# A change to a kernel

A Trainium2 kernel in raw Bass for eight cores. Each change is traced through the code before it is run; then its result is given, and at the end why.

## The inputs

From the reference program:

~~~python
kernel_name = 'mk_seq_preln_d1_jaxref_2048_846929'
def setup_inputs(seed: int = 0):
    np.random.seed(seed)
    _w = jnp.asarray
    def _L0_attn_setup():
        import jax, jax.numpy as jnp
        import numpy as np
        B, T, D, S = (4, 4096, 2048, 2048)
        EPS = 1e-05
        def _rmsnorm(x, w, eps):
            var = jnp.mean(jnp.square(x), axis=-1, keepdims=True)
            return x * jax.lax.rsqrt(var + eps) * w
        def _linear_scan(f, z):
            def step(h, fz):
                f_t, z_t = fz
                h = f_t * h + z_t
                return (h, h)
            h0 = jnp.zeros((f.shape[0], f.shape[2]), dtype=f.dtype)
            fT = jnp.swapaxes(f, 0, 1)
            zT = jnp.swapaxes(z, 0, 1)
            _, hs = jax.lax.scan(step, h0, (fT, zT))
            return jnp.swapaxes(hs, 0, 1)
        key = jax.random.key(seed)
        ks = jax.random.split(key, 10)
        sd = 1.0 / np.sqrt(D)
        ss = 1.0 / np.sqrt(S)
        return {'x': jax.random.normal(ks[0], (B, T, D), dtype=jnp.float32), 'rms_w': jnp.ones((D,), dtype=jnp.float32), 'Wf_w': jax.random.uniform(ks[1], (S, D), minval=-sd, maxval=sd, dtype=jnp.float32), 'Wf_b': jax.random.uniform(ks[2], (S,), minval=-sd, maxval=sd, dtype=jnp.float32), 'Wzg_w': jax.random.uniform(ks[3], (S, D), minval=-sd, maxval=sd, dtype=jnp.float32), 'Wz_w': jax.random.uniform(ks[4], (S, D), minval=-sd, maxval=sd, dtype=jnp.float32), 'Wga_w': jax.random.uniform(ks[5], (S, D), minval=-sd, maxval=sd, dtype=jnp.float32), 'Wgb_w': jax.random.uniform(ks[6], (S, D), minval=-sd, maxval=sd, dtype=jnp.float32), 'Wout_w': jax.random.uniform(ks[7], (D, S), minval=-ss, maxval=ss, dtype=jnp.float32), 'Wout_b': jax.random.uniform(ks[8], (D,), minval=-ss, maxval=ss, dtype=jnp.float32)}
    _L0_attn_in = _L0_attn_setup()
    def _L0_ffn_setup():
        import jax, jax.numpy as jnp
        import numpy as np
        TOPK = 2
        key = jax.random.key(seed)
        ks = jax.random.split(key, 6)
        B, T, H, S, r, ad = (2, 4096, 2048, 32, 16, 32)
        h = jax.random.normal(ks[0], (B, T, H), dtype=jnp.float32)
        Wr = jax.random.normal(ks[1], (S, H), dtype=jnp.float32) * 0.02
        U = jax.random.normal(ks[2], (S, H, r), dtype=jnp.float32) * 0.02
        V = jax.random.normal(ks[3], (S, r, H), dtype=jnp.float32) * 0.02
        attr = jax.random.normal(ks[4], (S, ad), dtype=jnp.float32) * 0.02
        Wa = jax.random.normal(ks[5], (1, ad), dtype=jnp.float32) * 0.02
        return {'h': h, 'Wr': Wr, 'U': U, 'V': V, 'attr': attr, 'Wa': Wa}
    _L0_ffn_in = _L0_ffn_setup()
    _d = {
        "L0_attn_x": _L0_attn_in["x"],
        "L0_attn_rms_w": _L0_attn_in["rms_w"],
        "L0_attn_Wf_w": _L0_attn_in["Wf_w"],
        "L0_attn_Wf_b": _L0_attn_in["Wf_b"],
        "L0_attn_Wzg_w": _L0_attn_in["Wzg_w"],
        "L0_attn_Wz_w": _L0_attn_in["Wz_w"],
        "L0_attn_Wga_w": _L0_attn_in["Wga_w"],
        "L0_attn_Wgb_w": _L0_attn_in["Wgb_w"],
        "L0_attn_Wout_w": _L0_attn_in["Wout_w"],
        "L0_attn_Wout_b": _L0_attn_in["Wout_b"],
        "L0_ffn_Wr": _L0_ffn_in["Wr"],
        "L0_ffn_U": _L0_ffn_in["U"],
        "L0_ffn_V": _L0_ffn_in["V"],
        "L0_ffn_attr": _L0_ffn_in["attr"],
        "L0_ffn_Wa": _L0_ffn_in["Wa"],
    }
    _x0 = _d["L0_attn_x"]
    _d["L0_attn_x"] = jax.random.normal(jax.random.fold_in(jax.random.key(seed), 1), (8, 2048, 2048), dtype=_x0.dtype)
    del _x0
    return _d
~~~

## The kernel

This version passes the check below. Parts that the changes do not touch are left out, as marked.

~~~python
import numpy as np
from contextlib import ExitStack
import concourse.bass as bass
import concourse.mybir as mybir
from concourse.bass_utils import run_bass_kernel_spmd
F32 = mybir.dt.float32
BF16 = mybir.dt.bfloat16
AF = mybir.ActivationFunctionType
ALU = mybir.AluOpType
AX = mybir.AxisListType
EPS = 1e-5
D = T = S = 2048
NE, R, AD = 32, 16, 32
KD = 16
NC = 16
NJ = 8
H = 512
GA, GB, ZG, Z, F = range(5)
A11, S3, A12, A22, S1, S2, S4 = range(7)
B11, T4, B21, B22, T1, T2, T3 = range(7)
BANK_A, BANK_D, BANK_B, BANK_C = range(4)
PRODUCTS = (("P1", A11, B11, BANK_A), ("P6", S2, T2, BANK_D), ("P7", S3, T3, BANK_B),
            ("P5", S1, T1, BANK_C), ("P2", A12, B21, BANK_A), ("P4", A22, T4, BANK_B),
            ("P3", S4, B22, BANK_C))
BANK_OF = {"11": BANK_A, "22": BANK_D, "21": BANK_B, "12": BANK_C}
STEPS = [(p, b, sc) for p, b in ((GA, 0), (GB, 0), (GA, 1), (GB, 1), (ZG, 0), (ZG, 1), (Z, 0), (Z, 1), (F, 0), (F, 1))
         for sc in range(2)]
NS = len(STEPS)
GROUPS = [(0, p, 1) for p in range(5)]
GROUPS += [(j, p, i) for j in range(1, NJ)
           for p, i in ((GA, 0), (GA, 1), (GB, 0), (GB, 1), (ZG, 0), (ZG, 1), (Z, 0), (F, 0), (Z, 1), (F, 1))]
NG = len(GROUPS)
WHEN = {key: g for g, key in enumerate(GROUPS)}
SET_OF = [5 + g if j == 0 else 5 * j + 5 + p for g, (j, p, i) in enumerate(GROUPS)]
NSET = SET_OF[-1] + 1
FIRST = {m: SET_OF.index(m) for m in range(5, NSET)}
LAST = {m: NG - 1 - SET_OF[::-1].index(m) for m in range(5, NSET)}
SUMS_IN = {FIRST[m] - (1 if m <= 10 or m % 5 == F else 2): m for m in range(6, NSET)}
def v_bank(c, n):
    return n if c >= NC - 3 else (4, 5, 6, 4)[n]
def step_bank(h):
    return 2 * ((h // 2) % 2) + h % 2
def base_of(g):
    return 4 * ((g + 1) % 2)
def quarter(step):
    return str(step[1] + 1) + str(step[2] + 1)
TR_BEHIND = {1: (4,), 3: (5, 6, 7), 5: (8,), 6: (9,), 7: (10,), 8: (11,), 10: (12,), 11: (13,), 13: (14,), 14: (15,)}
STATS_IN = {4: 9, 5: 10, 6: 11, 7: 12, 8: 13, 9: 14, 10: 15}
def tr_bank(c):
    return (4, 6, 0, 2)[c] if c < 4 else 4 + 2 * (c % 2)
QUARTERS = (B11, B21, T4, B22)
WEIGHTS_BEHIND = (3, 4, 7)
class Signal:
    def __init__(self, sem, known, step=1):
        self.sem, self.known, self.step = sem, known, step
        self.n = 0
        self.table = {}
    def mark(self, *key):
        self.n += self.step
        self.table[key] = self.n
        return self.step
    def at(self, *key):
        return self.known[key] if self.known else self.step
def build_program():
    return emit_program(emit_program({})[1])[0]
def emit_program(tables):
    nc = bass.Bass("TRN2", target_bir_lowering=False)
    x_h = nc.dram_tensor("x", [T, D], F32, kind="ExternalInput")
    wp_h = nc.dram_tensor("wp", [5 * NJ * 128, 4096], F32, kind="ExternalInput")
    wo_h = nc.dram_tensor("wo", [4 * 128, KD * 512], F32, kind="ExternalInput")
    u_h = nc.dram_tensor("u", [128, KD * 512], F32, kind="ExternalInput")
    v_h = nc.dram_tensor("v", [128, 4 * D], F32, kind="ExternalInput")
    wr_h = nc.dram_tensor("wr", [128, KD * NE], F32, kind="ExternalInput")
    rmsfb_h = nc.dram_tensor("rmsfb", [128, 2 * KD], F32, kind="ExternalInput")
    woutb_h = nc.dram_tensor("woutb", [1, D], F32, kind="ExternalInput")
    attwa_h = nc.dram_tensor("attwa", [AD, NE + 128], F32, kind="ExternalInput")
    id_h = nc.dram_tensor("idm", [128, 128], F32, kind="ExternalInput")
    out_h = nc.dram_tensor("out", [T, D], F32, kind="ExternalOutput")
    wob_h = nc.dram_tensor("wob", [4 * 128, KD * 512], BF16, kind="Internal")
    ub_h = nc.dram_tensor("ub", [128, KD * 512], BF16, kind="Internal")
    vb_h = nc.dram_tensor("vb", [128, 4 * D], BF16, kind="Internal")
    gs_h = nc.dram_tensor("gs", [8 * 128, 14 * 256], BF16, kind="Internal")
    es = ExitStack()
    E = es.enter_context
    aop = E(nc.sbuf_tensor("aop", [128, 2 * 7 * 8 * H], BF16))
    wset = E(nc.sbuf_tensor("wset", [128, 3 * 7 * 1024], BF16))
    cu = E(nc.sbuf_tensor("cu", [128, 6 * H], F32))
    sg = E(nc.sbuf_tensor("sg", [128, 2 * 2 * 1024], BF16))
    og = E(nc.sbuf_tensor("og", [128, 2 * 2 * 1024], BF16))
    zb = E(nc.sbuf_tensor("zb", [128, 2 * 2 * 1024], BF16))
    fh = E(nc.sbuf_tensor("fh", [128, 4 * 1024], BF16))
    idbf = E(nc.sbuf_tensor("idbf", [128, 128], BF16))
    rmsfb = E(nc.sbuf_tensor("rmsfb_s", [128, 2 * KD], F32))
    wr_sb = E(nc.sbuf_tensor("wr_sb", [128, KD * NE], BF16))
    attwa = E(nc.sbuf_tensor("attwa_s", [AD, NE + 128], F32))
    bout3 = E(nc.sbuf_tensor("bout3", [128, 512], F32))
    awb = E(nc.sbuf_tensor("awb", [128, NE], F32))
    s0 = E(nc.sbuf_tensor("s0", [128, 2], BF16))
    stats = E(nc.sbuf_tensor("stats", [128, 2 * 24], F32))
    lnp = E(nc.sbuf_tensor("lnp", [128, NC * 12], F32))
    l2 = E(nc.sbuf_tensor("l2", [128, 2 * 8], F32))
    rt = E(nc.sbuf_tensor("rt", [128, 2 * 16], F32))
    top8 = E(nc.sbuf_tensor("top8", [128, 2 * 8], F32))
    zap = E(nc.sbuf_tensor("zap", [128, 2 * NE], F32))
    msk = E(nc.sbuf_tensor("msk", [128, 2 * NE], F32))
    pexp = E(nc.sbuf_tensor("pexp", [128, 2 * NE], F32))
    g0 = E(nc.sbuf_tensor("g0", [128, 2 * NE], F32))
    junk = E(nc.sbuf_tensor("junk", [128, 2 * NE], F32))
    ps = [E(nc.psum_tensor(f"ps{i}", [128, 512], F32)) for i in range(8)]
    rmsw, wfb = rmsfb[:, 0:KD], rmsfb[:, KD:2 * KD]
    def a_op(i, op):
        return aop[:, (i * 7 + op) * 8 * H:(i * 7 + op + 1) * 8 * H]
    def w_op(m, op):
        return wset[:, ((m % 3) * 7 + op) * 1024:((m % 3) * 7 + op + 1) * 1024]
    def c_u(g, k):
        return cu[:, ((g % 2) * 3 + k) * H:((g % 2) * 3 + k + 1) * H]
    def block_of(buf, i, q):
        off = (i * 2 + int(q[1]) - 1) * 1024 + (int(q[0]) - 1) * H
        return buf[:, off:off + H]
    def state_of(buf, i, b):
        return buf[:, (i * 2 + b) * 1024:(i * 2 + b + 1) * 1024]
    def fb_of(q):
        off = (int(q[1]) - 1) * 1024 + (int(q[0]) - 1) * H
        return fh[:, off:off + H]
    xin0 = [a_op(i, op).bitcast(F32) for i in range(2) for op in (S1, S2, S4)]
    xn0 = [sg[:, 2048:4096], og[:, 2048:4096], zb[:, 2048:4096]]
    wstage = [a_op(1, op).bitcast(F32) for op in (A11, A12, S3, A22)] + [cu[:, 0:2048], fh[:].bitcast(F32)]
    aop0 = aop[:, 0:7 * 8 * H]
# ... lines 129 to 145 left out
    def signal(name, step=1):
        signals[name] = Signal(E(nc.semaphore(name)), tables.get(name, {}), step)
        return signals[name]
    rms_ld = signal("rms_ld", 16)
    att_ld = signal("att_ld", 16)
    idbf_ld = signal("idbf_ld", 16)
    wr_ld = signal("wr_ld", 16)
    x_ld = [signal(f"x_ld{b}", 16) for b in range(6)]
    st_ld = [signal(f"st_ld{b}", 16) for b in range(6)]
    w_ld = [signal(f"w_ld{s}", 16) for s in range(3)]
    cast_st = signal("cast_st", 16)
    g_st = [signal(f"g_st{b}", 16) for b in range(4)]
    wo_ld = [signal(f"wo_ld{n}", 16) for n in range(4)]
    uv_ld = [signal(f"uv_ld{n}", 16) for n in range(2)]
    b_ld = signal("b_ld", 16)
    g_ld = [signal(f"g_ld{b}", 16) for b in range(2)]
    x2_ld = [signal(f"x2_ld{b}", 16) for b in range(2)]
    h2t_ld = [signal(f"h2t_ld{b}", 16) for b in range(2)]
    gut_ld = [signal(f"gut_ld{b}", 16) for b in range(2)]
    out_st = [signal(f"out_st{b}", 16) for b in range(4)]
    pe_aw = signal("pe_aw")
    pe_tr = signal("pe_tr")
    pe_prod = signal("pe_prod")
    pe_wout = signal("pe_wout")
    pe_h2t = signal("pe_h2t")
    pe_route = signal("pe_route")
    pe_v = signal("pe_v")
    pool_xn = signal("pool_xn")
    pool_w = signal("pool_w")
    act_aw = signal("act_aw")
    act_ln = signal("act_ln")
    act_ev = signal("act_ev")
    act_c1 = signal("act_c1")
    act_gate = signal("act_gate")
    act_bias = signal("act_bias")
    act_ln2 = signal("act_ln2")
    act_route = signal("act_route")
    dve_init = signal("dve_init")
    dve_ln = signal("dve_ln")
    dve_ev = signal("dve_ev")
    dve_ssum = signal("dve_ssum")
    dve_tsum = signal("dve_tsum")
    dve_u = signal("dve_u")
    dve_gate = signal("dve_gate")
    dve_x1 = signal("dve_x1")
    dve_ln2 = signal("dve_ln2")
    dve_route = signal("dve_route")
    dve_out = signal("dve_out")
    def pool_program(e):
        def load_w(m):
            if m in (3, 4, 5, 6, 7):
                e.wait_ge(pe_prod.sem, pe_prod.at("step", m - 3, 1, 1))
            elif m >= 8:
                e.wait_ge(pe_prod.sem, pe_prod.at(LAST[m - 3], "P3"))
            n = m if m < 5 else m - 5
            e.dma_start(out=wset[:, (m % 3) * 7168:(m % 3) * 7168 + 4096],
                        in_=wp_h[n * 128:(n + 1) * 128, :]).then_inc(w_ld[m % 3].sem, w_ld[m % 3].mark(m))
        def xn_of(c):
            w = lnp[:, c * 12:(c + 1) * 12]
            e.wait_ge(x_ld[c % 6].sem, x_ld[c % 6].at(c))
            e.wait_ge(act_ln.sem, act_ln.at("shift", c))
            if c >= 3:
                e.wait_ge(pe_tr.sem, pe_tr.at(c - 3))
            e.tensor_scalar(xn0[c % 3], xin0[c % 6], w[:, 7:8], w[:, 10:11], ALU.mult, ALU.add
                            ).then_inc(pool_xn.sem, pool_xn.mark(c))
        def cast_w(m, q):
            half = QUARTERS[q] // 2
            e.wait_ge(st_ld[2 * m + half].sem, st_ld[2 * m + half].at(m, half))
            e.tensor_copy(w_op(m, QUARTERS[q]), wstage[2 * m + half][:, (QUARTERS[q] % 2) * 1024:(QUARTERS[q] % 2 + 1) * 1024]
                          ).then_inc(pool_w.sem, pool_w.mark(m, q))
        e.dma_start(out=idbf[:], in_=id_h[:, :]).then_inc(idbf_ld.sem, idbf_ld.mark("all"))
        for c in range(NC):
            xn_of(c)
            if c in WEIGHTS_BEHIND:
                for q in range(4):
                    cast_w(WEIGHTS_BEHIND.index(c), q)
            if c in (11, 13):
                load_w(c // 2 - 2)
        for m in range(5, NSET):
            load_w(m)
            if m == 8:
                e.dma_start(out=wr_sb[:], in_=wr_h[:, :]).then_inc(wr_ld.sem, wr_ld.mark("all"))
            if 12 <= m < 28 and m % 4 == 0:
                q = (m - 12) // 4
                e.dma_start(out=wob_h[q * 128:(q + 1) * 128, :], in_=wo_h[q * 128:(q + 1) * 128, :]
                            ).then_inc(cast_st.sem, cast_st.mark("wo", q))
            if m == 28:
                e.dma_start(out=ub_h[:, :], in_=u_h[:, :]).then_inc(cast_st.sem, cast_st.mark("u"))
            if m == 32:
                e.dma_start(out=vb_h[:, :], in_=v_h[:, :]).then_inc(cast_st.sem, cast_st.mark("all"))
    def sync_program(e):
        def load_x(c):
            if c >= 6:
                e.wait_ge(pool_xn.sem, pool_xn.at(c - 6))
            e.dma_start(out=xin0[c % 6], in_=x_h[c * 128:(c + 1) * 128, :]
                        ).then_inc(x_ld[c % 6].sem, x_ld[c % 6].mark(c))
        for c in range(NC):
            load_x(c)
            if c in WEIGHTS_BEHIND:
                m = WEIGHTS_BEHIND.index(c)
                for half in range(2):
                    e.dma_start(out=wstage[2 * m + half], in_=wp_h[m * 128:(m + 1) * 128, half * 2048:(half + 1) * 2048]
                                ).then_inc(st_ld[2 * m + half].sem, st_ld[2 * m + half].mark(m, half))
        gs_v = gs_h.ap().rearrange("(q p) (k t) -> p q k t", p=128, t=256)
        for j in range(NJ - 1):
            for i in range(2):
                for b in range(2):
                    e.wait_ge(dve_gate.sem, dve_gate.at(j, i, "gated", b))
                    e.dma_start(out=gs_v[:, 4 * i:4 * i + 4, 2 * j + b, :],
                                in_=state_of(og, i, b).rearrange("p (q t) -> p q t", q=4)
                                ).then_inc(g_st[2 * i + b].sem, g_st[2 * i + b].mark(j))
        for b in range(2):
            e.wait_ge(g_st[b].sem, g_st[b].at(NJ - 2))
        e.wait_ge(pe_prod.sem, pe_prod.at(LAST[NSET - 3], "P3"))
        load_g(e, 0)
        e.dma_start(out=wset[:, 3584:6656].bitcast(F32), in_=woutb_h[:, 0:1536].to_broadcast([128, 1536])
                    ).then_inc(b_ld.sem, b_ld.mark("012"))
        e.dma_start(out=bout[3], in_=woutb_h[:, 1536:2048].to_broadcast([128, 512])
                    ).then_inc(b_ld.sem, b_ld.mark("all"))
        e.wait_ge(pe_prod.sem, pe_prod.at(LAST[NSET - 2], "P3"))
        load_x2(e, 0)
        e.wait_ge(pe_prod.sem, pe_prod.at(NG - 1, "P3"))
        e.dma_start(out=wo_sb[3], in_=wob_h[384:512, :]).then_inc(wo_ld[3].sem, wo_ld[3].mark("all"))
# ... lines 269 to 272 left out
        def h2t_dma(c):
            e.wait_ge(act_ln2.sem, act_ln2.at("h2", c))
            e.wait_ge(dve_ln2.sem, dve_ln2.at("h2", c))
            if c >= 2:
                e.wait_ge(pe_route.sem, pe_route.at(c - 2, "hu"))
            e.dma_start_transpose(out=h2t[c % 2].rearrange("p (k t) -> p k t", k=KD), in_=h2[c % 2]
                                  ).then_inc(h2t_ld[c % 2].sem, h2t_ld[c % 2].mark(c))
        def gut_dma(c):
            e.wait_ge(dve_route.sem, dve_route.at(c, "gu"))
            if c >= 2:
                e.wait_ge(pe_v.sem, pe_v.at(c - 2, 3))
            e.dma_start_transpose(out=gut[c % 2].rearrange("p (k t) -> p k t", k=4), in_=gu[c % 2]
                                  ).then_inc(gut_ld[c % 2].sem, gut_ld[c % 2].mark(c))
# ... lines 286 to 311 left out
    def load_x2(e, c):
        e.dma_start(out=xin2[c % 2], in_=x_h[c * 128:(c + 1) * 128, :]
                    ).then_inc(x2_ld[c % 2].sem, x2_ld[c % 2].mark(c))
    def load_g(e, q):
        e.dma_start(out=gin[q % 2], in_=gs_h[q * 128:(q + 1) * 128, :]
                    ).then_inc(g_ld[q % 2].sem, g_ld[q % 2].mark(q))
    def store_out(e, c):
        e.wait_ge(dve_out.sem, dve_out.at(c, 3))
        e.dma_start(out=out_h[c * 128:(c + 1) * 128, :], in_=x1[c % 4]
                    ).then_inc(out_st[c % 4].sem, out_st[c % 4].mark(c))
    def wait_evac(e, c):
        e.wait_ge(dve_ev.sem, dve_ev.at(c))
        e.wait_ge(act_ev.sem, act_ev.at(c, KD - 1))
    def tensor_program(e):
        def transpose_x(c):
            e.wait_ge(pool_xn.sem, pool_xn.at(c))
            if c >= 4:
                wait_evac(e, c - 2 if c >= 6 else c - 4)
            for k in range(KD):
                ins = e.transpose(psb[tr_bank(c) + k // 8][:, (k % 8) * 128:(k % 8 + 1) * 128],
                                  xn0[c % 3][:, k * 128:(k + 1) * 128], idbf[:])
            ins.then_inc(pe_tr.sem, pe_tr.mark(c))
        def step(h):
# ... lines 335 to 353 left out
        def product(g, name, op, wop, bank):
            j, p, i = GROUPS[g]
            m = SET_OF[g]
            out = ps[base_of(g) + bank][:]
            for kk in range(8):
                ins = e.matmul(out, w_op(m, wop)[:, kk * 128:(kk + 1) * 128],
                               a_op(i, op)[:, kk * H:(kk + 1) * H],
                               start=(kk == 0 and name in ("P1", "P6", "P7", "P5")), stop=(kk == 7),
                               skip_group_check=True)
            ins.then_inc(pe_prod.sem, pe_prod.mark(g, name))
        def free(j, p, i, q):
            if p in (GA, ZG, F):
                e.wait_ge(act_gate.sem, act_gate.at(j, p, i, q))
            else:
                e.wait_ge(dve_gate.sem, dve_gate.at(j, p, i, q))
        def bank_free(g, q):
            if g == 1:
                h = NS - 4 + BANK_OF[q]
                free(0, STEPS[h][0], 0, quarter(STEPS[h]))
            elif g >= 2:
                free(*GROUPS[g - 2], q)
        def keep_busy(n, bank):
            for k in range(n):
                e.matmul(ps[bank][:, 0:128], idbf[:], idbf[:], start=True, stop=True)
# ... lines 378 to 435 left out
        def transpose_gu(c):
            e.wait_ge(dve_route.sem, dve_route.at(c, "gu"))
            for k in range(4):
                ins = e.transpose(gut_ps[:, k * 128:(k + 1) * 128], gu[c % 2][:, k * 128:(k + 1) * 128], idbf[:])
            ins.then_inc(pe_route.sem, pe_route.mark(c, "gut"))
# ... lines 441 to 457 left out
        def transpose_h2(c):
            e.wait_ge(act_ln2.sem, act_ln2.at("h2", c))
            e.wait_ge(dve_ln2.sem, dve_ln2.at("h2", c))
            e.wait_ge(dve_out.sem, dve_out.at(NC - 4, 3))
            for k in range(KD):
                ins = e.transpose(psb[4 + k // 8][:, (k % 8) * 128:(k % 8 + 1) * 128],
                                  h2[c % 2][:, k * 128:(k + 1) * 128], idbf[:])
            ins.then_inc(pe_h2t.sem, pe_h2t.mark(c))
# ... lines 466 to 481 left out
                e.wait_ge(dve_out.sem, dve_out.at(c - 1, 2))
            for k in range(KD):
                ins = e.matmul(ps[6][:], ht[:, k * 128:(k + 1) * 128], u_sb[:, k * 512:(k + 1) * 512],
                               start=(k == 0), stop=(k == KD - 1))
            ins.then_inc(pe_route.sem, pe_route.mark(c, "hu"))
        for c in range(NC - 1):
            wout(e, c, 0)
            wout(e, c, 1)
            wout(e, c, 2)
            wout(e, c, 3)
            if c == 2:
                e.wait_ge(uv_ld[1].sem, uv_ld[1].at("all"))
            if c >= 2:
                v_of(c - 2, range(4))
            if c == 1:
                e.wait_ge(uv_ld[0].sem, uv_ld[0].at("all"))
            if c >= 1:
                scores_and_u(c - 1)
        wout(e, NC - 1, 0)
        wout(e, NC - 1, 1)
        transpose_h2(NC - 2)
        transpose_gu(NC - 3)
        wout(e, NC - 1, 2)
        wout(e, NC - 1, 3)
        scores_and_u(NC - 2)
        v_of(NC - 3, range(4))
        transpose_h2(NC - 1)
        transpose_gu(NC - 2)
        v_of(NC - 2, range(1))
        scores_and_u(NC - 1)
        v_of(NC - 2, range(1, 3))
        transpose_gu(NC - 1)
        v_of(NC - 2, range(3, 4))
        v_of(NC - 1, range(4))
    def wout(e, c, n):
        if c == 0:
            e.wait_ge(wo_ld[n].sem, wo_ld[n].at("all"))
        if c % 2 == 0 and n == 0:
            e.wait_ge(g_ld[(c // 2) % 2].sem, g_ld[(c // 2) % 2].at(c // 2))
        e.wait_ge(act_bias.sem, act_bias.at(c, n))
        gt = gin[(c // 2) % 2]
        for k in range(KD):
            if k == KD - 2 and n == 0 and c in (0, 8):
                e.wait_ge(dve_gate.sem, dve_gate.at(NJ - 1, c // 8, "gated", 1))
            if k < KD - 2:
                tokens = gt[:, k * 256 + (c % 2) * 128:k * 256 + (c % 2 + 1) * 128]
            else:
                tokens = state_of(og, c // 8, k - KD + 2)[:, (c % 8) * 128:(c % 8 + 1) * 128]
            ins = e.matmul(ps[n][:], tokens,
                           wo_sb[n][:, k * 512:(k + 1) * 512], start=False, stop=(k == KD - 1),
                           skip_group_check=True)
        ins.then_inc(pe_wout.sem, pe_wout.mark(c, n))
    def scalar_program(e):
        def scale_of(c):
            w = lnp[:, c * 12:(c + 1) * 12]
            e.wait_ge(dve_ln.sem, dve_ln.at("stat", c))
            e.activation(w[:, 4:6], w[:, 2:4], AF.Ln).then_inc(act_ln.sem, act_ln.mark("ln", c))
            e.wait_ge(act_ln.sem, act_ln.at("ln", c))
            e.activation(w[:, 6:8], w[:, 4:6], AF.Exp, scale=-0.5).then_inc(act_ln.sem, act_ln.mark("rs", c))
            e.wait_ge(act_ln.sem, act_ln.at("rs", c))
            e.activation(w[:, 9:11], w[:, 6:8], AF.Identity, scale=w[:, 11:12]
                         ).then_inc(act_ln.sem, act_ln.mark("shift", c))
        def evac_of(c):
            i, half, t0 = c // 8, (c // 4) % 2, (c % 4) * 128
            e.wait_ge(pe_tr.sem, pe_tr.at(c))
            for k in range(8, KD):
                dst = a_op(i, (A11, A12, S3, A22)[2 * half + k // 8])
                e.activation(dst[:, (k % 8) * H + t0:(k % 8) * H + t0 + 128],
                             psb[tr_bank(c) + k // 8][:, (k % 8) * 128:(k % 8 + 1) * 128], AF.Identity,
                             scale=rmsw[:, k:k + 1]).then_inc(act_ev.sem, act_ev.mark(c, k))
        def bias_of(c, n):
            if c > 0:
                e.wait_ge(dve_x1.sem, dve_x1.at(c - 1, n))
            e.activation(ps[n][:], bout[n], AF.Identity,
                         bias=lnp[:, c * 12 + 9:c * 12 + 10]).then_inc(act_bias.sem, act_bias.mark(c, n))
        def gate_of(j, p, i, q, bank):
            if p == F:
                blk = 2 * j + int(q[1]) - 1
                if (j, i) != (0, 0):
                    jp, ip = (j, 0) if i else (j - 1, 1)
                    e.wait_ge(dve_gate.sem, dve_gate.at(jp, ip, "scan", int(q[1]) - 1))
                e.activation(fb_of(q), bank[:], AF.Sigmoid, bias=wfb[:, blk:blk + 1]
                             ).then_inc(act_gate.sem, act_gate.mark(j, p, i, q))
                return
            if p == ZG:
                e.wait_ge(dve_gate.sem, dve_gate.at(j, GB, i, q))
            elif j > 0:
                e.wait_ge(dve_gate.sem, dve_gate.at(j - 1, Z, i, q))
            elif i == 1:
                e.wait_ge(pe_tr.sem, pe_tr.at(NC - 1))
            e.activation(block_of(sg, i, q), bank[:], AF.Silu if p == GA else AF.Sigmoid
                         ).then_inc(act_gate.sem, act_gate.mark(j, p, i, q))
        def group_gate(g, q):
            if q == "11":
                e.wait_ge(pe_prod.sem, pe_prod.at(g, "P2"))
            else:
                e.wait_ge(dve_u.sem, dve_u.at(g, q))
            gate_of(*GROUPS[g], q, ps[base_of(g) + BANK_OF[q]])
        e.dma_start(out=rmsfb[:], in_=rmsfb_h[:, :]).then_inc(rms_ld.sem, rms_ld.mark("all"))
        e.dma_start(out=attwa[:], in_=attwa_h[:, :]).then_inc(att_ld.sem, att_ld.mark("all"))
        e.wait_ge(dve_init.sem, dve_init.at("junk"))
        e.activation(junk[:, 1:2], junk[:, 0:1], AF.Exp)
        scale_of(0)
        scale_of(1)
        e.wait_ge(rms_ld.sem, rms_ld.at("all"))
        evac_of(0)
        scale_of(2)
        scale_of(3)
        evac_of(1)
        evac_of(2)
        evac_of(3)
        scale_of(4)
        def step_gates(h):
            for k in (h - 1, h):
                p, b, sc = STEPS[k]
                e.wait_ge(pe_prod.sem, pe_prod.at("step", p, b, sc))
                gate_of(0, p, 0, quarter(STEPS[k]), ps[step_bank(k)])
        step_gates(1)
        scale_of(5)
        evac_of(4)
        scale_of(6)
        scale_of(7)
        evac_of(5)
        evac_of(6)
        evac_of(7)
        scale_of(8)
        for h in range(4, NS):
            if h in STATS_IN:
                scale_of(STATS_IN[h])
            for c in TR_BEHIND.get(h, ()):
                evac_of(c)
            if STEPS[h][2] == 1 and STEPS[h][0] in (GA, ZG, F):
                step_gates(h)
        e.wait_ge(pe_aw.sem, pe_aw.at("all"))
        e.activation(awb[:], ps[7][:, 0:NE], AF.Sigmoid).then_inc(act_aw.sem, act_aw.mark("all"))
        for g in range(NG):
            gates = GROUPS[g][1] in (GA, ZG, F)
            e.wait_ge(pe_prod.sem, pe_prod.at(g, "P1"))
            if g >= 2:
                e.wait_ge(dve_u.sem, dve_u.at(g - 2, "u2"))
            e.activation(c_u(g, 0), ps[base_of(g) + BANK_A][:], AF.Identity).then_inc(act_c1.sem, act_c1.mark(g))
            if g == NG - 2:
                for n in range(3):
                    if n == 0:
                        e.wait_ge(cast_st.sem, cast_st.at("all"))
                        e.wait_ge(pe_prod.sem, pe_prod.at(NG - 3, "P3"))
                    e.dma_start(out=wo_sb[n], in_=wob_h[n * 128:(n + 1) * 128, :]
                                ).then_inc(wo_ld[n].sem, wo_ld[n].mark("all"))
            if gates:
                group_gate(g, "22")
                group_gate(g, "11")
                if g == NG - 1:
                    e.wait_ge(b_ld.sem, b_ld.at("all"))
                    for q in ("22", "11", "21", "12"):
                        e.wait_ge(dve_gate.sem, dve_gate.at(NJ - 1, Z, 1, q))
                    for n in range(4):
                        bias_of(0, n)
                group_gate(g, "21")
                group_gate(g, "12")
        def h2_of(c):
            w = l2[:, (c % 2) * 8:(c % 2 + 1) * 8]
            e.wait_ge(dve_ln2.sem, dve_ln2.at("stat", c))
            e.activation(w[:, 3:4], w[:, 2:3], AF.Ln).then_inc(act_ln2.sem, act_ln2.mark("ln", c))
            e.wait_ge(act_ln2.sem, act_ln2.at("ln", c))
            e.activation(w[:, 4:5], w[:, 3:4], AF.Exp, scale=-0.5).then_inc(act_ln2.sem, act_ln2.mark("rs", c))
            e.wait_ge(act_ln2.sem, act_ln2.at("rs", c))
            e.activation(w[:, 5:6], w[:, 6:7], AF.Identity, scale=w[:, 4:5]
                         ).then_inc(act_ln2.sem, act_ln2.mark("shift", c))
            e.wait_ge(act_ln2.sem, act_ln2.at("shift", c))
            if c >= 2:
                e.wait_ge(h2t_ld[c % 2].sem, h2t_ld[c % 2].at(c - 2))
            e.activation(h2[c % 2][:, 0:1024], x1[c % 4][:, 0:1024], AF.Identity,
                         bias=w[:, 5:6], scale=w[:, 4:5]).then_inc(act_ln2.sem, act_ln2.mark("h2", c))
        def gut_of(c):
            e.wait_ge(pe_route.sem, pe_route.at(c, "gut"))
            if c >= 2:
                e.wait_ge(pe_v.sem, pe_v.at(c - 2, 3))
            e.activation(gut[c % 2], gut_ps, AF.Identity).then_inc(act_route.sem, act_route.mark(c, "gut"))
        def h2t_of(c):
            e.wait_ge(pe_h2t.sem, pe_h2t.at(c))
            if c >= 2:
                e.wait_ge(pe_route.sem, pe_route.at(c - 2, "hu"))
            e.activation(h2t[c % 2][:, 1024:2048], psb[5], AF.Identity
                         ).then_inc(act_ln2.sem, act_ln2.mark("h2t", c))
        def exp_of(c):
            r = rt[:, (c % 2) * 16:(c % 2 + 1) * 16]
            e.wait_ge(dve_route.sem, dve_route.at(c, "msk"))
            e.activation(pexp[:, (c % 2) * NE:(c % 2 + 1) * NE], sc_ps, AF.Exp,
                         bias=r[:, 0:1], accum_out=r[:, 1:2]).then_inc(act_route.sem, act_route.mark(c, "exp"))
        for c in range(NC - 1):
            if c >= 1:
                bias_of(c, 3)
            bias_of(c + 1, 0)
            bias_of(c + 1, 1)
            bias_of(c + 1, 2)
            h2_of(c)
            if c >= 1:
                exp_of(c - 1)
        bias_of(NC - 1, 3)
        h2t_of(NC - 2)
        gut_of(NC - 3)
        h2_of(NC - 1)
        exp_of(NC - 2)
        h2t_of(NC - 1)
        gut_of(NC - 2)
        exp_of(NC - 1)
        gut_of(NC - 1)
    def vector_program(e):
        def stats_of(c):
            w = lnp[:, c * 12:(c + 1) * 12]
            st = stats[:, (c % 2) * 24:(c % 2 + 1) * 24]
            x = xin0[c % 6]
            e.wait_ge(x_ld[c % 6].sem, x_ld[c % 6].at(c))
            for q in range(4):
                e.bn_stats(st[:, 6 * q:6 * q + 6], x[:, q * 512:(q + 1) * 512]
                           ).then_inc(dve_ln.sem, dve_ln.mark("bns", c, q))
            e.wait_ge(dve_ln.sem, dve_ln.n)
            e.bn_aggr(w[:, 0:2], st).then_inc(dve_ln.sem, dve_ln.mark("aggr", c))
            e.wait_ge(dve_ln.sem, dve_ln.n)
            e.tensor_scalar(w[:, 3:4], w[:, 1:2], 1.0 + EPS, EPS * EPS, ALU.mult, ALU.add
                            ).then_inc(dve_ln.sem, dve_ln.mark("var", c))
            e.tensor_scalar_add(w[:, 2:3], w[:, 1:2], EPS).then_inc(dve_ln.sem, dve_ln.mark("var1", c))
            e.tensor_scalar_mul(w[:, 11:12], w[:, 0:1], -1.0).then_inc(dve_ln.sem, dve_ln.mark("stat", c))
        def evac_of(c):
            i, half, t0 = c // 8, (c // 4) % 2, (c % 4) * 128
            dst = a_op(i, S3 if half else A11).rearrange("p (k t) -> p k t", k=8)[:, :, t0:t0 + 128]
            e.wait_ge(pe_tr.sem, pe_tr.at(c))
            e.tensor_tensor(dst, psb[tr_bank(c)].rearrange("p (k t) -> p k t", k=8),
                            rmsw[:, 0:8].rearrange("p (k o) -> p k o", o=1).to_broadcast([128, 8, 128]),
                            ALU.mult).then_inc(dve_ev.sem, dve_ev.mark(c))
        def s_sums_12(i):
            wait_evac(e, 8 * i + 6)
            wait_evac(e, 8 * i + 7)
            e.wait_ge(pool_xn.sem, pool_xn.at(NC - 1))
            e.tensor_tensor(a_op(i, S1), a_op(i, S3), a_op(i, A22), ALU.add
                            ).then_inc(dve_ssum.sem, dve_ssum.mark(i, "S1"))
            e.wait_ge(dve_ssum.sem, dve_ssum.n)
            e.tensor_tensor(a_op(i, S2), a_op(i, S1), a_op(i, A11), ALU.subtract
                            ).then_inc(dve_ssum.sem, dve_ssum.mark(i, "S2"))
            e.wait_ge(dve_ssum.sem, dve_ssum.n)
        def s_sums_34(i):
            if i == 0:
                e.wait_ge(pe_prod.sem, pe_prod.at("step", F, 1, 1))
            e.tensor_tensor(a_op(i, S3), a_op(i, A11), a_op(i, S3), ALU.subtract
                            ).then_inc(dve_ssum.sem, dve_ssum.mark(i, "S3"))
            e.tensor_tensor(a_op(i, S4), a_op(i, A12), a_op(i, S2), ALU.subtract
                            ).then_inc(dve_ssum.sem, dve_ssum.mark(i, "S4"))
        def t_sums(m):
            e.wait_ge(w_ld[m % 3].sem, w_ld[m % 3].at(m))
            e.tensor_tensor(w_op(m, T1), w_op(m, T4), w_op(m, B11), ALU.subtract).then_inc(dve_tsum.sem, dve_tsum.mark(m, "T1"))
            e.tensor_tensor(w_op(m, T3), w_op(m, B22), w_op(m, T4), ALU.subtract).then_inc(dve_tsum.sem, dve_tsum.mark(m, "T3"))
            e.wait_ge(dve_tsum.sem, dve_tsum.n)
            e.tensor_tensor(w_op(m, T2), w_op(m, B22), w_op(m, T1), ALU.subtract).then_inc(dve_tsum.sem, dve_tsum.mark(m, "T2"))
            e.wait_ge(dve_tsum.sem, dve_tsum.n)
            e.tensor_tensor(w_op(m, T4), w_op(m, B21), w_op(m, T2), ALU.subtract).then_inc(dve_tsum.sem, dve_tsum.mark(m, "T4"))
        def gate_of(j, p, i, q, bank):
            if j == 0 and i == 1:
                e.wait_ge(pe_tr.sem, pe_tr.at(NC - 1))
            if p == GB:
                e.wait_ge(act_gate.sem, act_gate.at(j, GA, i, q))
                if j > 0:
                    e.wait_ge(g_st[2 * i + int(q[1]) - 1].sem, g_st[2 * i + int(q[1]) - 1].at(j - 1))
                dst = block_of(og, i, q)
            else:
                e.wait_ge(act_gate.sem, act_gate.at(j, ZG, i, q))
                dst = block_of(zb, i, q)
            e.tensor_tensor(dst, bank[:], block_of(sg, i, q), ALU.mult
                            ).then_inc(dve_gate.sem, dve_gate.mark(j, p, i, q))
        def group_gate(g, q):
            if q == "11":
                e.wait_ge(pe_prod.sem, pe_prod.at(g, "P2"))
            else:
                e.wait_ge(dve_u.sem, dve_u.at(g, q))
            gate_of(*GROUPS[g], q, ps[base_of(g) + BANK_OF[q]])
        def scan(j, i, b):
            e.wait_ge(act_gate.sem, act_gate.at(j, F, i, "2" + str(b + 1)))
            e.wait_ge(act_gate.sem, act_gate.at(j, F, i, "1" + str(b + 1)))
            e.wait_ge(dve_gate.sem, dve_gate.n)
            e.tensor_tensor_scan(fh[:, (2 + b) * 1024:(3 + b) * 1024], fh[:, b * 1024:(b + 1) * 1024],
                                 state_of(zb, i, b), s0[:, b:b + 1] if i else 0.0, ALU.mult, ALU.add
                                 ).then_inc(dve_gate.sem, dve_gate.mark(j, i, "scan", b))
        def gated(j, i, b):
            e.wait_ge(dve_gate.sem, dve_gate.at(j, i, "scan", b))
            hb = fh[:, (2 + b) * 1024:(3 + b) * 1024]
            if i == 0:
                e.tensor_copy(s0[:, b:b + 1], hb[:, 1023:1024]).then_inc(dve_gate.sem, dve_gate.mark(j, i, "state", b))
            e.tensor_tensor(state_of(og, i, b), state_of(og, i, b), hb, ALU.mult
                            ).then_inc(dve_gate.sem, dve_gate.mark(j, i, "gated", b))
        e.memset(junk[:], 0.0).then_inc(dve_init.sem, dve_init.mark("junk"))
        for c in range(4):
            stats_of(c)
        e.wait_ge(rms_ld.sem, rms_ld.at("all"))
        for c in range(4):
            evac_of(c)
        stats_of(4)
        stats_of(5)
        stats_of(6)
        evac_of(4)
        stats_of(7)
        evac_of(5)
        evac_of(6)
        evac_of(7)
        def step_gate(h):
            p, b, sc = STEPS[h]
            e.wait_ge(pe_prod.sem, pe_prod.at("step", p, b, sc))
            gate_of(0, p, 0, quarter(STEPS[h]), ps[step_bank(h)])
        step_gate(2)
        step_gate(3)
        stats_of(8)
        for h in range(4, NS):
            if h in STATS_IN:
                stats_of(STATS_IN[h])
            if STEPS[h][0] in (GB, Z):
                step_gate(h)
            for c in TR_BEHIND.get(h, ()):
                evac_of(c)
            if h == 14:
                s_sums_12(1)
                s_sums_34(1)
            if h == 15:
                t_sums(5)
                s_sums_12(0)
        scan(0, 0, 0)
        for g in range(NG):
            j, p, i = GROUPS[g]
            base = base_of(g)
            bank_b, bank_c, bank_d = ps[base + BANK_B], ps[base + BANK_C], ps[base + BANK_D]
            c1, u2, u3 = c_u(g, 0), c_u(g, 1), c_u(g, 2)
            jp, pp, ip = GROUPS[g - 1] if g > 0 else (0, F, 0)
            after = pp == F
            e.wait_ge(pe_prod.sem, pe_prod.at(g, "P6"))
            e.wait_ge(act_c1.sem, act_c1.at(g))
            e.tensor_tensor(u2, bank_d[:], c1, ALU.add).then_inc(dve_u.sem, dve_u.mark(g, "u2"))
            e.wait_ge(pe_prod.sem, pe_prod.at(g, "P7"))
            e.wait_ge(dve_u.sem, dve_u.at(g, "u2"))
            e.tensor_tensor(u3, bank_b[:], u2, ALU.add).then_inc(dve_u.sem, dve_u.mark(g, "u3"))
            e.wait_ge(pe_prod.sem, pe_prod.at(g, "P5"))
            e.wait_ge(dve_u.sem, dve_u.at(g, "u3"))
            e.tensor_tensor(bank_d[:], bank_c[:], u3, ALU.add).then_inc(dve_u.sem, dve_u.mark(g, "22"))
            if after:
                scan(jp, ip, 1)
            if p in (GB, Z):
                group_gate(g, "22")
                group_gate(g, "11")
            if g in SUMS_IN:
                t_sums(SUMS_IN[g])
            e.wait_ge(pe_prod.sem, pe_prod.at(g, "P4"))
            e.tensor_tensor(bank_b[:], bank_b[:], u2, ALU.add).then_inc(dve_u.sem, dve_u.mark(g, "21"))
            if p in (GB, Z):
                group_gate(g, "21")
            if after:
                gated(jp, ip, 0)
            e.wait_ge(pe_prod.sem, pe_prod.at(g, "P3"))
            e.tensor_tensor(bank_c[:], bank_c[:], u2, ALU.add).then_inc(dve_u.sem, dve_u.mark(g, "12"))
            if p in (GB, Z):
                group_gate(g, "12")
            if after:
                gated(jp, ip, 1)
            if g == 2:
                s_sums_34(0)
            if p == F:
                scan(j, i, 0)
        lnp3 = lnp[:].rearrange("p (c w) -> p c w", w=12)
        e.tensor_scalar_add(lnp3[:, :, 8:9], lnp3[:, :, 6:7], 1.0).then_inc(dve_ln.sem, dve_ln.mark("one"))
        scan(NJ - 1, 1, 1)
        gated(NJ - 1, 1, 0)
        gated(NJ - 1, 1, 1)
        e.wait_ge(dve_ln.sem, dve_ln.at("one"))
        def x1_of(c, n):
            cols = slice(n * 512, (n + 1) * 512)
            st = stats[:, (c % 2) * 24:(c % 2 + 1) * 24]
            if n == 0:
                e.wait_ge(x2_ld[c % 2].sem, x2_ld[c % 2].at(c))
                if c >= 4:
                    e.wait_ge(out_st[c % 4].sem, out_st[c % 4].at(c - 4))
            e.wait_ge(pe_wout.sem, pe_wout.at(c, n))
            e.scalar_tensor_tensor(x1[c % 4][:, cols], xin2[c % 2][:, cols],
                                   lnp[:, c * 12 + 8:c * 12 + 9], ps[n][:], ALU.mult, ALU.add
                                   ).then_inc(dve_x1.sem, dve_x1.mark(c, n))
            e.wait_ge(dve_x1.sem, dve_x1.at(c, n))
            e.bn_stats(st[:, 6 * n:6 * n + 6], x1[c % 4][:, cols]
                       ).then_inc(dve_ln2.sem, dve_ln2.mark("bns", c, n))
        for c in range(NC - 1):
            x1_of(c, 0)
            x1_of(c, 1)
            x1_of(c, 2)
            x1_of(c, 3)
            if c >= 2:
                add_v(e, c - 2)
            norm2(e, c)
            if c >= 1:
                route_head(e, c - 1)
                route_tail(e, c - 1)
        x1_of(NC - 1, 0)
        x1_of(NC - 1, 1)
        h2t_half(e, NC - 2)
        x1_of(NC - 1, 2)
        x1_of(NC - 1, 3)
        norm2(e, NC - 1)
        route_head(e, NC - 2)
        route_tail(e, NC - 2)
        h2t_half(e, NC - 1)
        add_v(e, NC - 3)
        route_head(e, NC - 1)
        route_tail(e, NC - 1)
        add_v(e, NC - 2)
        add_v(e, NC - 1)
    def norm2(e, c):
        st = stats[:, (c % 2) * 24:(c % 2 + 1) * 24]
        w = l2[:, (c % 2) * 8:(c % 2 + 1) * 8]
        e.wait_ge(dve_ln2.sem, dve_ln2.n)
        if c >= 2:
            e.wait_ge(act_ln2.sem, act_ln2.at("h2", c - 2))
        e.bn_aggr(w[:, 0:2], st).then_inc(dve_ln2.sem, dve_ln2.mark("aggr", c))
        e.wait_ge(dve_ln2.sem, dve_ln2.n)
        e.tensor_scalar_add(w[:, 2:3], w[:, 1:2], EPS).then_inc(dve_ln2.sem, dve_ln2.mark("var", c))
        e.tensor_scalar_mul(w[:, 6:7], w[:, 0:1], -1.0).then_inc(dve_ln2.sem, dve_ln2.mark("stat", c))
        e.wait_ge(act_ln2.sem, act_ln2.at("shift", c))
        if c >= 2:
            e.wait_ge(h2t_ld[c % 2].sem, h2t_ld[c % 2].at(c - 2))
        e.tensor_scalar(h2[c % 2][:, 1024:2048], x1[c % 4][:, 1024:2048], w[:, 4:5], w[:, 5:6],
                        ALU.mult, ALU.add).then_inc(dve_ln2.sem, dve_ln2.mark("h2", c))
    def h2t_half(e, c):
        e.wait_ge(pe_h2t.sem, pe_h2t.at(c))
        if c >= 2:
            e.wait_ge(pe_route.sem, pe_route.at(c - 2, "hu"))
        e.tensor_copy(h2t[c % 2][:, 0:1024], psb[4]).then_inc(dve_ln2.sem, dve_ln2.mark("h2t", c))
# ... lines 909 to 922 left out
    def route_tail(e, c):
# ... lines 924 to 927 left out
        e.wait_ge(act_route.sem, act_route.at(c, "exp"))
        e.scalar_tensor_tensor(gg, px, 1.0, mk, ALU.mult, ALU.mult, accum_out=r[:, 2:3]
                               ).then_inc(dve_route.sem, dve_route.mark(c, "g0"))
        e.wait_ge(dve_route.sem, dve_route.n)
        e.scalar_tensor_tensor(jk, gg, 1.0, awb[:], ALU.mult, ALU.mult, accum_out=r[:, 3:4]
                               ).then_inc(dve_route.sem, dve_route.mark(c, "gaw"))
        e.scalar_tensor_tensor(r[:, 4:5], r[:, 1:2], 1e-8, r[:, 2:3], ALU.mult, ALU.add
                               ).then_inc(dve_route.sem, dve_route.mark(c, "den"))
        e.wait_ge(dve_route.sem, dve_route.n)
        e.reciprocal(r[:, 5:6], r[:, 4:5]).then_inc(dve_route.sem, dve_route.mark(c, "rec"))
        e.wait_ge(dve_route.sem, dve_route.n)
        e.tensor_scalar(r[:, 6:7], r[:, 3:4], r[:, 5:6], 0.2, ALU.mult, ALU.mult
                        ).then_inc(dve_route.sem, dve_route.mark(c, "gate"))
        e.wait_ge(dve_route.sem, dve_route.n)
        e.tensor_scalar(r[:, 7:8], r[:, 6:7], 0.9, r[:, 5:6], ALU.add, ALU.mult
                        ).then_inc(dve_route.sem, dve_route.mark(c, "rf"))
        e.wait_ge(dve_route.sem, dve_route.n)
# ... lines 945 to 949 left out
        e.scalar_tensor_tensor(gu[b].rearrange("p (e r) -> p e r", r=R),
                               ps[6][:].rearrange("p (e r) -> p e r", r=R), r[:, 7:8],
                               gg.rearrange("p (e o) -> p e o", o=1).to_broadcast([128, NE, R]),
                               ALU.mult, ALU.mult).then_inc(dve_route.sem, dve_route.mark(c, "gu"))
    def add_v(e, c):
        for n in range(4):
            cols = slice(n * 512, (n + 1) * 512)
            e.wait_ge(pe_v.sem, pe_v.at(c, n))
            e.tensor_tensor(x1[c % 4][:, cols], x1[c % 4][:, cols], ps[v_bank(c, n)][:], ALU.add
                            ).then_inc(dve_out.sem, dve_out.mark(c, n))
    with es, nc.Block() as block:
# ... lines 961 to 966 left out
def host_layouts(ins):
# ... lines 968 to 970 left out
    for pr, name in enumerate(order):
        W = f32(f"L0_attn_{name}").reshape(NJ, 2, 128, 2, 8, 128)
# ... lines 973 to 988 left out
def kernel(**ins):
    x = np.asarray(ins["L0_attn_x"], dtype=np.float32)
    B = x.shape[0]
# ... lines 992 to 1002 left out
~~~

## The check

Each version is built for the chip and then run in the instruction-level simulator with its race detector on. The run must end, and the outputs must be finite and agree with the reference within bounds. A version can fail by a data race, a semaphore race, a deadlock, NaN or inf, wrong values, a read of memory that it has not written, or a refusal by the build. The simulator fills memory that was never written with NaN and refuses most reads of bytes that still belong to an earlier tile. The race detector takes semaphore waits and drains, with what follows from them, as order. Queue order serves between TensorE's matmuls and transposes, except in the row-tile case below; on another engine it does not order a compute instruction's write after an earlier compute instruction's read, whatever the distance. It also counts as data races, when nothing orders them, two engines on one PSUM bank and 32-partition quadrant, reads included; two matmuls from different row tiles of one tiling mode into one bank and quadrant; and two Pool instructions in which different Q7 cores both read or both write the same 16 partitions, the cores being counted from each operand's start partition. A wait on an engine's compute instruction covers its earlier compute instructions. Most reads of SBUF or PSUM bytes last written under another tensor's name are refused, padding included.

## Change 1, to the kernel above

~~~diff
--- before.py
+++ after.py
@@ -203,10 +203,10 @@
         def xn_of(c):
             w = lnp[:, c * 12:(c + 1) * 12]
             e.wait_ge(x_ld[c % 6].sem, x_ld[c % 6].at(c))
-            e.wait_ge(act_ln.sem, act_ln.at("shift", c))
+            e.wait_ge(act_ln.sem, act_ln.at("rs", c))
             if c >= 3:
                 e.wait_ge(pe_tr.sem, pe_tr.at(c - 3))
-            e.tensor_scalar(xn0[c % 3], xin0[c % 6], w[:, 7:8], w[:, 10:11], ALU.mult, ALU.add
+            e.tensor_scalar(xn0[c % 3], xin0[c % 6], w[:, 0:1], w[:, 7:8], ALU.subtract, ALU.mult
                             ).then_inc(pool_xn.sem, pool_xn.mark(c))
         def cast_w(m, q):
             half = QUARTERS[q] // 2
@@ -538,9 +538,6 @@
             e.activation(w[:, 4:6], w[:, 2:4], AF.Ln).then_inc(act_ln.sem, act_ln.mark("ln", c))
             e.wait_ge(act_ln.sem, act_ln.at("ln", c))
             e.activation(w[:, 6:8], w[:, 4:6], AF.Exp, scale=-0.5).then_inc(act_ln.sem, act_ln.mark("rs", c))
-            e.wait_ge(act_ln.sem, act_ln.at("rs", c))
-            e.activation(w[:, 9:11], w[:, 6:8], AF.Identity, scale=w[:, 11:12]
-                         ).then_inc(act_ln.sem, act_ln.mark("shift", c))
         def evac_of(c):
             i, half, t0 = c // 8, (c // 4) % 2, (c % 4) * 128
             e.wait_ge(pe_tr.sem, pe_tr.at(c))
@@ -700,8 +697,7 @@
             e.wait_ge(dve_ln.sem, dve_ln.n)
             e.tensor_scalar(w[:, 3:4], w[:, 1:2], 1.0 + EPS, EPS * EPS, ALU.mult, ALU.add
                             ).then_inc(dve_ln.sem, dve_ln.mark("var", c))
-            e.tensor_scalar_add(w[:, 2:3], w[:, 1:2], EPS).then_inc(dve_ln.sem, dve_ln.mark("var1", c))
-            e.tensor_scalar_mul(w[:, 11:12], w[:, 0:1], -1.0).then_inc(dve_ln.sem, dve_ln.mark("stat", c))
+            e.tensor_scalar_add(w[:, 2:3], w[:, 1:2], EPS).then_inc(dve_ln.sem, dve_ln.mark("stat", c))
         def evac_of(c):
             i, half, t0 = c // 8, (c // 4) % 2, (c % 4) * 128
             dst = a_op(i, S3 if half else A11).rearrange("p (k t) -> p k t", k=8)[:, :, t0:t0 + 128]
@@ -842,6 +838,8 @@
             if p == F:
                 scan(j, i, 0)
         lnp3 = lnp[:].rearrange("p (c w) -> p c w", w=12)
+        e.scalar_tensor_tensor(lnp3[:, :, 9:10], lnp3[:, :, 0:1], -1.0, lnp3[:, :, 6:7], ALU.mult, ALU.mult
+                               ).then_inc(dve_ln.sem, dve_ln.mark("shift"))
         e.tensor_scalar_add(lnp3[:, :, 8:9], lnp3[:, :, 6:7], 1.0).then_inc(dve_ln.sem, dve_ln.mark("one"))
         scan(NJ - 1, 1, 1)
         gated(NJ - 1, 1, 0)
~~~

### Trace

1. The hunks, in order.
 - Pool `xn_of`: the wait moves from `act_ln` "shift" to "rs". The scalars become `w[:, 0:1]` and `w[:, 7:8]`, with subtract then mult.
 - ACT `scale_of`: the "rs" wait and the Identity that wrote `w[:, 9:11]` go, with one `act_ln` mark per chunk.
 - DVE `stats_of`: the write of column 11 goes, and "stat" moves onto the write of column 2.
 - DVE tail: one `scalar_tensor_tensor` writes column 9 of all 16 chunks, marked `dve_ln` "shift", ahead of "one".

2. Pool arithmetic. Before, column 10 was col 7 * (-mean), giving x*rs - mean*rs. Now `ALU.subtract, ALU.mult` gives (x - mean)*rs, the same value. Both scalars are fp32 `[128, 1]` SBUF operands, as columns 7 and 10 were. Column 10 has no other printed reader.

3. Is column 0 ordered for Pool? `e.bn_aggr(w[:, 0:2], st)` comes before "stat" on DVE. ACT's Ln waits `dve_ln.at("stat", c)`, the Exp waits "ln", and Pool waits "rs". For c = 0, 8 and 15 alike this chain reaches the aggregate, because a wait on a DVE instruction covers the earlier ones. Column 7 comes from the Exp itself, which carries "rs". This closes.

4. Counts. `act_ln` falls from 3 to 2 per chunk: "ln" of c = 0 at 1, "rs" at 2; c = 1 at 3 and 4; c = 15 at 31 and 32. `dve_ln` per chunk is four bns, aggr, var, stat: 7 rather than 8, so c = 0 has "stat" at 7 and c = 15 at 112. "shift" is then 113 and "one" 114. The values come from `mark` and are looked up by key, and no printed `act_ln.at("shift", ...)` remains; `act_ln2` keeps its own "shift". The Ln reads `w[:, 2:4]`: column 3 by "var" and column 2 by "stat", both covered.

5. The removed ACT wait on "rs" guarded only the removed read of column 6. The next chunk's Ln uses other columns of `lnp`, so nothing else leaned on that wait.

6. The new DVE instruction: inputs `lnp3[:, :, 0:1]` and `lnp3[:, :, 6:7]`, output `lnp3[:, :, 9:10]`, each `[128, 16, 1]` fp32 from partition 0, so both SBUF inputs start in one quadrant. Column 0 was waited on long before. Column 6 is covered by the many ACT waits in the group loop. The value -mean*rs is what column 9 held. The following `tensor_scalar_add` writes column 8 and does not touch column 9.

7. Who reads column 9, and when? `bias_of` has `bias=lnp[:, c * 12 + 9:c * 12 + 10]`. For c = 0 its only guard, `if c > 0`, is skipped. Its callers run inside ACT's group loop: at `g == NG - 1`, after `group_gate(g, "22")` and `group_gate(g, "11")`, come the waits for `b_ld` and `dve_gate.at(NJ - 1, Z, 1, q)`, then `bias_of(0, n)` for n = 0 to 3. Only afterwards come `group_gate(g, "21")` and "12".

8. Where is the write? After DVE's `for g in range(NG)`. The last trip, GROUPS[NG-1] = (7, F, 1), ends with `scan(j, i, 0)`, which waits `act_gate.at(j, F, i, "2" + str(b + 1))`, that is "21" of (7, F, 1). ACT issues that gate after the four `bias_of(0, n)`, so its increment covers them. The new write of column 9 therefore always follows the reads at c = 0.

9. Is that pair a race? The chain read, gate "21", scan wait, write orders it, so it is no data race. It is a fixed order with the wrong side first.

10. Did anything else write column 9 of chunk 0? Before, the ACT Identity onto `w[:, 9:11]` did. The remaining printed writers of `lnp` are columns 0:2, 2, 3, 4:6, 6:8 and 8. `lnp` is its own `sbuf_tensor` and no printed memset covers it. So bytes 36 to 39 of each partition of `lnp` are unwritten when `bias_of(0, 0)` reads them. The simulator has NaN there.

11. Later chunks: `bias_of(1, n)` waits `dve_x1.at(0, n)`, and `x1_of` follows the shift write on DVE, so c = 1 to 15 read a written column. No cycle arises: no added wait exists, and the shift waits only on DVE's own earlier progress.

12. Weighing: the statistics side and the later chunks hold. The certain fault, on every schedule, is the read of column 9 for chunk 0 ahead of its only writer. It is met first as a read of never-written SBUF. The forecast is a failure by an unwritten read, with NaN as the neighbouring description.

Verdict before the run: it reads memory that it has not written, or goes out of bounds (chance of passing: 3 in 100).

### Result

The version read memory that it had not written, or went out of bounds.

~~~text
RuntimeError: Attempt to read data for sbuf tensor lnp (id: 21) accessed memory that's uninitialized
~~~

## Why change 1 failed

Another version passed the same check. Against the failing version:

~~~diff
--- before.py
+++ after.py
@@ -631,6 +631,7 @@
                     e.wait_ge(b_ld.sem, b_ld.at("all"))
                     for q in ("22", "11", "21", "12"):
                         e.wait_ge(dve_gate.sem, dve_gate.at(NJ - 1, Z, 1, q))
+                    e.wait_ge(dve_ln.sem, dve_ln.at("shift"))
                     for n in range(4):
                         bias_of(0, n)
                 group_gate(g, "21")
@@ -797,6 +798,10 @@
             if h == 15:
                 t_sums(5)
                 s_sums_12(0)
+        lnp3 = lnp[:].rearrange("p (c w) -> p c w", w=12)
+        e.wait_ge(act_ln.sem, act_ln.at("rs", NC - 1))
+        e.scalar_tensor_tensor(lnp3[:, :, 9:10], lnp3[:, :, 0:1], -1.0, lnp3[:, :, 6:7], ALU.mult, ALU.mult
+                               ).then_inc(dve_ln.sem, dve_ln.mark("shift"))
         scan(0, 0, 0)
         for g in range(NG):
             j, p, i = GROUPS[g]
@@ -837,9 +842,6 @@
                 s_sums_34(0)
             if p == F:
                 scan(j, i, 0)
-        lnp3 = lnp[:].rearrange("p (c w) -> p c w", w=12)
-        e.scalar_tensor_tensor(lnp3[:, :, 9:10], lnp3[:, :, 0:1], -1.0, lnp3[:, :, 6:7], ALU.mult, ALU.mult
-                               ).then_inc(dve_ln.sem, dve_ln.mark("shift"))
         e.tensor_scalar_add(lnp3[:, :, 8:9], lnp3[:, :, 6:7], 1.0).then_inc(dve_ln.sem, dve_ln.mark("one"))
         scan(NJ - 1, 1, 1)
         gated(NJ - 1, 1, 0)
~~~

The message names `lnp`, uninitialised; it does not name the reading instruction, but by the printed code that is `bias_of(0, 0)`, and the repair, which changes only when column 9 is written and waited for, agrees. The change deleted ACT's Identity into `w[:, 9:11]`, which had filled column 9 of each chunk early. Its replacement writes `lnp3[:, :, 9:10]` on DVE after the whole group loop.

`bias_of(0, n)` reads `lnp[:, c * 12 + 9:c * 12 + 10]` on ACT inside that loop, at `g == NG - 1`, before `group_gate(g, "21")`. DVE's last trip ends in `scan(j, i, 0)`, which waits `act_gate.at(j, F, i, "2" + str(b + 1))`, the "21" gate that ACT issues after those reads. So the read precedes the only writer on every schedule.

The repair's second hunk issues the write before `scan(0, 0, 0)`, behind `act_ln.at("rs", NC - 1)`; the third hunk removes the late copy. The first makes ACT wait for "shift" before `bias_of(0, n)`. The placement is what cures it: ACT's `dve_gate` waits just before `bias_of(0, n)` already cover a DVE write issued ahead of the group loop, so the added wait restates that order. The wait alone, with the late write, would close a cycle (neither half was run alone).

By the code, a chip would be harmed too: chunk 0's bias would be whatever column 9 held. The rule, that memory must be written before it is read, comes from the check's text and the message.

The trace in hindsight. Steps 7 to 10 decided it: reader, late writer, the "21" gate fixing their order, no other writer of column 9. The recount holds: `dve_ln` 7 per chunk, 112 after 16, "shift" 113, "one" 114; `act_ln` 32; bytes 36 to 39.

Step 10 says "The remaining printed writers of `lnp` are columns 0:2, 2, 3, 4:6, 6:8 and 8", which omits the new column 9 write; step 8 had placed that one. Step 5 says that the removed wait guarded only a read of column 6; the removed Identity read `w[:, 6:8]`, columns 6 and 7, which changes nothing in the outcome. Step 11's "`x1_of` follows the shift write on DVE" holds. The result, with the repair that passed, shows that no left-out line fills column 9 first.

To carry over. When a change replaces an early per-chunk write with one batched write on another engine, find the earliest reader of each column, including any first trip whose guard is skipped, and check that the new write is issued and waited for before it.
